# A change to a kernel

A Trainium2 kernel in Tile. Each change is traced through the code before it is run; then its result is given, and at the end why.

## The inputs

From the reference program:

~~~python
kernel_name = 'mk_hybrid_d2_jaxref_r8_54c0f6'
~~~

The reference program's inputs, by name, type and shape:

~~~text
L0_attn_a_x: float32 [4, 1024, 128]
L0_attn_a_Wqkv: float32 [128, 384]
L0_attn_a_bqkv: float32 [384]
L0_attn_a_Wo: float32 [128, 128]
L0_attn_a_bo: float32 [128]
L0_attn_b_Wqkv: float32 [128, 384]
L0_attn_b_bqkv: float32 [384]
L0_attn_b_r_sigma: float32 []
L0_attn_b_Wproj: float32 [128, 128]
L0_attn_b_bproj: float32 [128]
L0_ffn_W: float32 [8, 128, 128]
L0_ffn_b: float32 [8, 128]
L0_ffn_logits: float32 [8]
L0_ffn_u: float32 [8]
L1_attn_a_Wq: float32 [128, 128]
L1_attn_a_Wk: float32 [128, 128]
L1_attn_a_Wv: float32 [128, 128]
L1_attn_a_u: float32 [16, 8]
L1_attn_a_v: float32 [16, 8]
L1_attn_a_Wo: float32 [128, 128]
L1_attn_a_bo: float32 [128]
L1_attn_b_Wq: float32 [128, 128]
L1_attn_b_bq: float32 [128]
L1_attn_b_Wk: float32 [128, 128]
L1_attn_b_bk: float32 [128]
L1_attn_b_Wv: float32 [128, 128]
L1_attn_b_bv: float32 [128]
L1_attn_b_Wo: float32 [128, 128]
L1_attn_b_bo: float32 [128]
L1_ffn_weight: float32 [128, 128]
L1_ffn_disha: float32 [64, 128]
~~~

## The kernel

This version passes the check below. Parts that the changes do not touch are left out, as marked.

~~~python
import math
from contextlib import ExitStack
import numpy as np
import concourse.bass as bass
import concourse.tile as tile
from concourse import mybir
from concourse._compat import with_exitstack
F32 = mybir.dt.float32
F32R = mybir.dt.float32r
BF16 = mybir.dt.bfloat16
I32 = mybir.dt.int32
U32 = mybir.dt.uint32
AF = mybir.ActivationFunctionType
ALU = mybir.AluOpType
AX = mybir.AxisListType
PSUM = bass.MemoryType.PSUM
B, T, C, H, D = 4, 1024, 128, 16, 8
NT = T // 128
SCALE = 1.0 / math.sqrt(D)
NEG = -1.0e30
EPS = 1e-5
L0A, L0B, L1A, L1B = range(4)
UNITS = [(0, 0), (0, 1), (1, 0), (0, 2), (1, 1), (2, 0), (0, 3), (1, 2),
         (2, 1), (3, 0), (1, 3), (2, 2), (3, 1), (2, 3), (3, 2), (3, 3)]
NE = 6
# ... lines 26 to 34 stand in the diff
    ctx.enter_context(tc.manual_schedule())
    cp = ctx.enter_context(tc.tile_pool(name="cp", bufs=1))
    sp = ctx.enter_context(tc.tile_pool(name="sp", bufs=1))
    dp = ctx.enter_context(tc.tile_pool(name="dp", bufs=2, space=bass.MemoryType.DRAM))
    pS = ctx.enter_context(tc.tile_pool(name="pS", bufs=NS, space=PSUM))
    pM = ctx.enter_context(tc.tile_pool(name="pM", bufs=NM, space=PSUM))
    pX = ctx.enter_context(tc.tile_pool(name="pX", bufs=1, space=PSUM))
    ev = ["act"]
    def load(name, shape, src=None, dt=F32):
        t = cp.tile(shape, dt, tag=name, name=name)
        nc.sync.dma_start(t, io[name] if src is None else src)
        return t
    def bc(name, cols):
        t = cp.tile([128, cols], F32, tag=name + "_bc", name=name + "_bc")
        nc.sync.dma_start(t, io[name].partition_broadcast(128) if len(io[name].shape) == 1
                          else io[name].to_broadcast([128, cols]))
        return t
    X = [cp.tile([128, NT, C], F32, tag=f"x{b}", name=f"x{b}") for b in range(B)]
    nc.sync.dma_start(X[0], io["x"][0].rearrange("(t p) c -> p t c", p=128))
    ident = load("ident", [128, 128])
    w0a = load("w0a", [128, 384])
    b0a = load("b0a", [128, 2])
    b0av = bc("b0av", 128)
    for b in range(1, B):
# ... lines 59 to 96 stand in the diff
    w0b = load("w0b", [128, 384])
    b0b = load("b0b", [128, 2])
# ... lines 99 to 108 stand in the diff
    b1b = load("b1b", [128, 4])
    b1bv = bc("b1bv", 128)
    wo1b = load("wo1b", [128, 128])
    bo1b = bc("bo1b", 128)
    def misc():
        return pM.tile([128, 512], F32, tag="mx", name="misc")
    def evac(dst, src, bias=None):
        if ev[0] == "act":
            nc.scalar.activation(dst, src, AF.Identity, bias=0.0 if bias is None else bias, scale=1.0)
        elif bias is None:
            nc.vector.tensor_copy(dst, src)
        else:
            nc.vector.tensor_scalar(dst, src, bias, None, op0=ALU.add)
# ... lines 122 to 138 left out
    def setup_ffn():
        nc.scalar.activation(g1, lu[:, 8:16], AF.Ln)
        nc.scalar.activation(g2, g1, AF.Ln, scale=-1.0)
# ... lines 142 to 151 left out
        nc.vector.tensor_copy(gm[:, 2:3], gi[:, 0:1])
        nc.vector.tensor_copy(gm[:, 3:4], io_p)
        nc.vector.tensor_scalar(gm[:, 1:2], gm[:, 2:3], 128.0, gm[:, 3:4], op0=ALU.mult, op1=ALU.add)
# ... lines 155 to 162 stand in the diff
        m = misc()
        nc.tensor.transpose(m[:, 0:128], ww, ident)
        nc.vector.tensor_tensor(wf1, m[:, 0:128], dd, ALU.add)
    PJ = 880
    SIMPLE = [("ev", 1150), ("pool", 1250)]
    def I(fn, pe=0, post=(), dep=False):
        return fn, pe, list(post), dep
    def ln_items(x, dst):
        st = [None]
        def stats(lo):
            if lo == 0:
                st[0] = (sp.tile([128, NT, 6], F32, tag="st", bufs=2, name="st"),
                         sp.tile([128, NT, 2], F32, tag="mv", bufs=2, name="mv"))
# ... lines 176 to 187 left out
        def norm(lo):
            r = st[1]
            for t in range(lo, lo + 2):
                if ev[0] == "act":
                    nc.scalar.activation(dst[0][:, t, :], x[:, t, :], AF.Identity, bias=r[:, 1, t:t + 1],
                                         scale=r[:, 0, t:t + 1])
                else:
                    nc.vector.tensor_scalar(dst[0][:, t, :], x[:, t, :], r[:, 0, t:t + 1], r[:, 1, t:t + 1],
                                            op0=ALU.mult, op1=ALU.add)
# ... lines 197 to 208 stand in the diff
            evac(dst[0][:, 512 * c:512 * c + 512], m)
        return [I(lambda c=c: go(c), pe=460, post=[("ev", 560)], dep=c == 0) for c in (0, 1)]
    def s512(tag, dt=F32):
        return sp.tile([128, 512], dt, tag=tag, bufs=2 if tag in ("f0", "hi", "lo") else 1, name=tag)
    def split(xf, hi, scr, pat, c, rows=128):
        lo = s512("lo", F32R)
        nc.gpsimd.tensor_tensor(lo[:rows], xf, hi[:rows].bitcast(F32), ALU.subtract)
        for s, part in enumerate(pat):
            nc.sync.dma_start(scr[s][:, 512 * c:512 * c + 512],
                              (hi if part == "h" else lo)[:rows].bitcast(F32))
    def mm(dst, w, rhs):
        nc.tensor.matmul(dst, w, rhs, start=True, stop=True)
# ... lines 221 to 223 left out
        u = U()
        u.l, u.b = l, b
        return u
# ... lines 227 to 238 stand in the diff
                u.A = dp.tile([3, 128, T], F32, tag="as", bufs=2, name="as_")
                u.B = dp.tile([3, 128, T], F32, tag="bs", bufs=2, name="bs_")
                u.sd = sp.tile([128, NT, H], F32, tag="sd", bufs=1, name="sd")
                u.vs = sp.tile([128, NT, C], F32, tag="vs", bufs=1, name="vs")
        items.insert(0, I(alloc))
        def proj(w, c):
            m = misc()
            mm(m, w, xt[0][:, 512 * c:512 * c + 512])
            return m
        def simple(w, bias, scr, pat, c):
            m = proj(w, c)
            f, hi = s512("f0"), s512("hi", F32R)
            evac(f, m, bias)
            evac(hi, m, bias)
            split(f, hi, scr, pat, c)
        def vproj(w, bias, c):
            m = misc()
            for t in range(4):
                mm(m[:, 128 * t:128 * t + 128], xt[0][:, 512 * c + 128 * t:512 * c + 128 * t + 128], w)
            dst = u.V[:, 4 * c:4 * c + 4, :, 0:8]
            src = m.rearrange("p (t h d) -> p t h d", t=4, h=H)
            if bias is None:
                evac(dst, src)
            else:
                nc.vector.tensor_tensor(dst, src, bias.rearrange("p (h d) -> p h d", h=H).unsqueeze(1)
                                        .to_broadcast([128, 4, H, D]), ALU.add)
# ... lines 265 to 303 left out
        else:
# ... lines 305 to 320 left out
            if l == L1A:
                def qa(c):
                    m = proj(w1a[:, 0:128], c)
# ... lines 324 to 329 stand in the diff
                    hold["tab"] = tab(512 * c)
                def qb(c):
                    m = proj(w1a[:, 128:256], c)
                    hold["s"] = s512("f2")
                    evac(hold["s"], m, uv1a[:, 2:3])
                    rot(hold["a"], hold["s"], hold["tab"], u.A, "hlh", c, True)
# ... lines 336 to 363 stand in the diff
                    m = proj(w1b[:, 256 * k:256 * k + 128], c)
                    hold["x"] = s512("f%d" % k)
                    evac(hold["x"], m, b1b[:, 2 * k:2 * k + 1])
# ... lines 367 to 381 left out
        fq, fk, fu = FQ[ring], FK[ring], FU[ring]
# ... lines 383 to 428 left out
    NCH = {L0A: 2, L1A: 3, L1B: 2}
    def b_items(u, g, ring):
        l = u.l
# ... lines 432 to 477 stand in the diff
            m = misc()
            nc.tensor.transpose(m[0:32, 0:128], mq.rearrange("p j h t -> p (j h t)"), ident)
            hi = sp.tile([32, 128], F32R, tag="mhi", bufs=2, name="mhi")
            lo = sp.tile([32, 128], F32R, tag="mlo", bufs=2, name="mlo")
            nc.vector.tensor_scalar(hi, m[0:32, 0:128], -1.0, None, op0=ALU.mult)
            nc.vector.scalar_tensor_tensor(lo, m[0:32, 0:128], -1.0, hi.bitcast(F32), op0=ALU.mult, op1=ALU.subtract)
            ms = dp.tile([2, 32, 128], F32, tag="ms", bufs=4, name="ms")
            nc.sync.dma_start(ms[0], hi.bitcast(F32))
            nc.sync.dma_start(ms[1], lo.bitcast(F32))
            for j in range(2):
                src = ms.rearrange("s (j r) p -> s j (r p)", j=2)[:, j, :]
                nc.sync.dma_start(FQ[ring][64 * j + 32:64 * j + 34].bitcast(F32), src)
# ... lines 490 to 502 stand in the diff
        for qc in range(2):
            kts = list(range(NT))
# ... lines 505 to 513 stand in the diff
        kd = slice(128 * kt, 128 * kt + 128)
        dg = kt - 4 * qc
# ... lines 516 to 540 stand in the diff
        elif l == L1A and dg == 0:
# ... lines 542 to 562 stand in the diff
            for c in range(4):
# ... lines 564 to 584 stand in the diff
                return
            ri = sp.tile([128, 4, 4], F32, tag="ri", bufs=2, name="ri")
            if l == L1A:
# ... lines 588 to 591 left out
                ev = sp.tile([128, 4, 4, 8], F32, tag="ev", bufs=2, name="ev")
# ... lines 593 to 603 left out
    def chain_D(u):
# ... lines 605 to 610 left out
        items = []
# ... lines 612 to 619 left out
        items.append(I(lambda: badd(bo), 0, [("pool", 2400)]))
        ot_l = []
# ... lines 622 to 627 stand in the diff
            items.append(I(lambda: badd(bf0), 0, [("pool", 2400)]))
        items += [I(lambda c=c: outp(xt, wf, c), PJ, [("dve", 640)], not c) for c in range(2)]
# ... lines 630 to 641 stand in the diff
        return "act" if free["act"] <= free["dve"] + evbias[0] else "dve"
    evbias = [0.0]
    def go(fn, pe, post, ready, m):
        ev[0] = pick_ev()
        t = max(free["pe"], ready) if pe else max(ready, free["pe"] if m != "x" else ready)
        if pe:
# ... lines 648 to 654 stand in the diff
            t = max(free[eng], t + HOP) + d
            free[eng] = t
        fn()
        return t
    def alone(v):
        return v + 1 == NQ or us[quarters[v + 1][0]].l == L0B
    csteps = []
    bsteps = []
    qinfo = {}
    cpos = 0.0
# ... lines 665 to 690 stand in the diff
    e_out = 0
    ci, chp = 0, 0
    bi_ = 0
    pend = []
    m_ready = {}
    f_ready = {}
    f_next = 0
# ... lines 698 to 737 stand in the diff
            cand.append((r, 0, "hot"))
        cprog = csteps[ci][3] if ci < len(csteps) else cpos
        if ci < len(csteps):
# ... lines 741 to 769 stand in the diff
                r = max(r, bg_end + HOP)
            if pe:
                r = max(r, xfree[0])
# ... lines 773 to 780 stand in the diff
        if now:
            c = min(now, key=lambda c: c[1])
# ... lines 783 to 788 stand in the diff
            if pe:
                xfree.append(e)
                xfree.pop(0)
# ... lines 792 to 813 stand in the diff
                pend.append((v, i, x, e + HOP))
                chp = 0
                ci += 1
        elif kind == "AV":
            v, i, x, r = pend.pop(0)
# ... lines 819 to 828 stand in the diff
                av_free = t2 + HOP
# ... lines 830 to 843 stand in the diff
                def after2(e, v=v):
                    m_ready[v] = e + 6000.0
                def after1(e, f2=f2, after2=after2):
# ... lines 847 to 863 stand in the diff
        a = np.asarray(a)
        lead = a.shape[:-1]
        a = a.reshape(*lead, 4, 2, 2, 8)
        if flip:
            a = a.reshape(*lead, 4, 2, 2, 2, 4)[..., ::-1, :].reshape(*lead, 4, 2, 2, 8)
        n = len(lead)
        return a.transpose(*range(n), n + 3, n, n + 2, n + 1).reshape(*lead, 128)
    cat = lambda *a: np.ascontiguousarray(np.concatenate(a, axis=-1))
    col = lambda *a: np.ascontiguousarray(np.stack(a, axis=-1))
# ... lines 873 to 877 left out
    d |= {"w0b": cat(P(W[:, :128]), P(W[:, 128:256]), W[:, 256:]),
          "b0b": col(P(bb[:128]), P(bb[128:256])), "b0bv": bb[None, 256:],
          "wo0b": i["L0_attn_b_Wproj"], "bo0b": i["L0_attn_b_bproj"][None],
          "rs": np.asarray(i["L0_attn_b_r_sigma"]).reshape(1, 1),
          "ffw": i["L0_ffn_W"].reshape(1024, 128), "ffb": i["L0_ffn_b"],
# ... lines 883 to 890 stand in the diff
    d |= {"w1b": cat(P(wq), P(wq, True), P(wk), P(wk, True), wv),
          "b1b": col(P(bq), P(bq, True), P(bk), P(bk, True)), "b1bv": i["L1_attn_b_bv"][None],
# ... lines 893 to 901 left out
    bits = (cc.view(np.uint32).astype(np.uint64) + 0x800) & 0xFFFFF000
    hi = bits.astype(np.uint32).view(f32)
# ... lines 904 to 914 stand in the diff
    import concourse.bacc as _bacc
    from concourse.bass_utils import run_bass_kernel_spmd as _run
# ... lines 917 to 927 left out
~~~

## The check

Each version is built for the chip and then run in the instruction-level simulator with its race detector on. The run must end, and the outputs must be finite and agree with the reference within bounds. A version can fail by a data race, a semaphore race, a deadlock, NaN or inf, wrong values, a read of memory that it has not written, or a refusal by the build. The simulator fills memory that was never written with NaN and refuses most reads of bytes that still belong to an earlier tile. Tile gives a tile its slot at its first write; tiles of one tag take their slots in the order in which the code first writes them, while other ready work may be reordered; a deadlock over slots is found when the kernel is built. The race detector takes semaphore waits and drains, with what follows from them, as order. Queue order serves between TensorE's matmuls and transposes, except in the row-tile case below; on another engine it does not order a compute instruction's write after an earlier compute instruction's read, whatever the distance. It also counts as data races, when nothing orders them, two engines on one PSUM bank and 32-partition quadrant, reads included; two matmuls from different row tiles of one tiling mode into one bank and quadrant; and two Pool instructions in which different Q7 cores both read or both write the same 16 partitions, the cores being counted from each operand's start partition. A wait on an engine's compute instruction covers its earlier compute instructions. Most reads of SBUF or PSUM bytes last written under another tensor's name are refused, padding included.

## Change 1, to the kernel above

~~~diff
--- before.py
+++ after.py
@@ -26,9 +26,42 @@
 NS = 3
 NM = 4
 GRP = 1
+PRJ = 0.3
+FILL = True
+FT = 0.6
+MAXF = 8
+BR = 8.0
+LEADC = 5
+KICK = True
 BGAP = 800.0
 LEAD = 9000.0
 HOP = 120.0
+class Gate:
+    P = 4096 / 1.2
+    def __init__(self):
+        self.tick, self.act, self.last, self.warm = 0, 0.0, 0.0, False
+    def at(self, t):
+        while t >= (self.tick + 1) * self.P:
+            self.warm = self.act >= (0.385 if self.warm else 0.765) * self.P
+            self.tick += 1
+            self.last, self.act = self.act, 0.0
+    def load(self, t):
+        self.at(t)
+        return (self.last + self.act) / (self.P + t - self.tick * self.P)
+    def run(self, t, ns, rows):
+        while ns > 0:
+            self.at(t)
+            d = min(ns, 214.0)
+            ns -= d
+            d *= 1.0 if self.warm else 2.0
+            end = (self.tick + 1) * self.P
+            a = min(d, end - t)
+            self.act += a * rows
+            t += d
+            if d > a:
+                self.at(t)
+                self.act += (d - a) * rows
+        return t
 @with_exitstack
 def tile_hybrid(ctx: ExitStack, tc: tile.TileContext, io: dict, units=UNITS):
     nc = tc.nc
@@ -59,38 +92,46 @@
         nc.sync.dma_start(X[b], io["x"][b].rearrange("(t p) c -> p t c", p=128))
     idb = cp.tile([128, 128], BF16, tag="idb", name="idb")
     nc.vector.tensor_copy(idb, ident)
-    sel = load("sel", [128, 36])
+    zb = cp.tile([128, 9], BF16, tag="zb", name="zb")
+    nc.vector.memset(zb, 0.0)
     ones16 = load("ones16", [128, 16])
+    k512 = cp.tile([128, 1], F32, tag="k512", name="k512")
+    npow = cp.tile([128, NT], F32, tag="npow", name="npow")
+    nc.gpsimd.memset(npow, -0.5)
     mb_a = cp.tile([128, 512], BF16, tag="mb_a", name="mb_a")
     mb_l1 = cp.tile([128, 512], BF16, tag="mb_l1", name="mb_l1")
-    nc.gpsimd.memset(mb_a, 0.0)
-    nc.gpsimd.memset(mb_l1, 0.0)
     mc_a = cp.tile([128, 128], BF16, tag="mc_a", name="mc_a")
     mc_l1 = cp.tile([128, 129], BF16, tag="mc_l1", name="mc_l1")
     mc_u = cp.tile([128, 2, 128], BF16, tag="mc_u", name="mc_u")
-    for m in (mc_a, mc_l1, mc_u):
-        nc.gpsimd.memset(m, 0.0)
-    for m, pattern, base, mult in ((mb_a[:, 0:128], [[1, 128]], 0, -1), (mb_l1[:, 128:256], [[-1, 128]], 0, 1),
-                                   (mb_l1[:, 256:384], [[1, 128]], -2, -1), (mb_l1[:, 384:385], [[0, 1]], 126, -1),
-                                   (mc_a, [[-1, 128]], 0, 1),
-                                   (mc_l1[:, 0:1], [[0, 1]], -1, 1), (mc_l1[:, 1:129], [[1, 128]], 0, -1),
-                                   (mc_u, [[0, 2], [-1, 128]], -2, 1)):
-        nc.gpsimd.affine_select(m, m, pattern=pattern, compare_op=ALU.is_ge, fill=NEG, base=base,
-                                channel_multiplier=mult)
-    npow = cp.tile([128, NT], F32, tag="npow", name="npow")
-    nc.gpsimd.memset(npow, -0.5)
+    def masks(*parts):
+        for m, pattern, base, mult in parts:
+            nc.gpsimd.affine_select(m, m, pattern=pattern, compare_op=ALU.is_ge, fill=NEG, base=base,
+                                    channel_multiplier=mult)
+    def setup_masks(l1):
+        for m in (mb_l1, mc_l1, mc_u) if l1 else (mb_a, mc_a):
+            nc.gpsimd.memset(m, 0.0)
+        if l1:
+            masks((mb_l1[:, 128:256], [[-1, 128]], 0, 1), (mb_l1[:, 256:384], [[1, 128]], -2, -1),
+                  (mb_l1[:, 384:385], [[0, 1]], 126, -1), (mc_l1[:, 0:1], [[0, 1]], -1, 1),
+                  (mc_l1[:, 1:129], [[1, 128]], 0, -1), (mc_u, [[0, 2], [-1, 128]], -2, 1))
+        else:
+            masks((mb_a[:, 0:128], [[1, 128]], 0, -1), (mc_a, [[-1, 128]], 0, 1))
     FQ = [cp.tile([128, 2, T], F32R, tag=f"fq{i}", name=f"fq{i}") for i in range(3)]
     FK = [cp.tile([128, 2, T], F32R, tag=f"fk{i}", name=f"fk{i}") for i in range(3)]
     FU = [cp.tile([128, 2, T], F32R, tag=f"fu{i}", name=f"fu{i}") for i in range(3)]
-    for t in FQ + FU:
-        nc.gpsimd.memset(t.bitcast(F32), 0.0)
-    fki = sp.tile([128, 1024], F32, tag="e", bufs=6, name="fki")
+    nc.vector.memset(FQ[0].bitcast(F32), 0.0)
+    fki = sp.tile([128, 1024], F32, tag="e", bufs=NE, name="fki")
     for j in range(2):
         nc.sync.dma_start(fki[64 * j + 32:64 * j + 64, :], io["fki"])
-    for i in range(3):
+    fk_set = set()
+    def setup_fk(i):
+        fk_set.add(i)
+        if i:
+            nc.gpsimd.memset(FQ[i].bitcast(F32), 0.0)
         for j in range(2):
+            r = slice(64 * j + 32, 64 * j + 64)
             for hp in range(2):
-                nc.vector.tensor_copy(FK[i][64 * j + 32:64 * j + 64, hp, :], fki[64 * j + 32:64 * j + 64, :])
+                nc.vector.tensor_copy(FK[i][r, hp, :], fki[r, :])
     av = cp_av = pX.tile([128, 512], F32, tag="av", name="av")
     nc.vector.memset(av, 0.0)
     wo0a = load("wo0a", [128, 128])
@@ -99,10 +140,8 @@
     wo0b = load("wo0b", [128, 128])
     b0bv, bo0a, bo0b = bc("b0bv", 128), bc("bo0a", 128), bc("bo0b", 128)
     rs = bc("rs", 1)
-    w1a = load("w1a", [128, 384])
-    w1at = load("w1at", [128, 384])
+    w1a = load("w1a", [128, 512])
     uv1a = load("uv1a", [128, 3])
-    u1a = bc("u1a", 128)
     wo1a = load("wo1a", [128, 128])
     bo1a = bc("bo1a", 128)
     w1b = load("w1b", [128, 640])
@@ -155,8 +194,8 @@
         nc.vector.tensor_copy(off, gm[:, 1:3])
         nc.gpsimd.indirect_dma_start(wf0, None, io["ffw"], bass.IndirectOffsetOnAxis(off[:, 0:1], 0))
         nc.gpsimd.indirect_dma_start(bf0, None, io["ffb"], bass.IndirectOffsetOnAxis(off[:, 1:2], 0))
-        ww = sp.tile([128, 128], F32, tag="e", bufs=6, name="ww")
-        dd = sp.tile([128, 128], F32, tag="e", bufs=6, name="dd")
+        ww = sp.tile([128, 128], F32, tag="e", bufs=NE, name="ww")
+        dd = sp.tile([128, 128], F32, tag="e", bufs=NE, name="dd")
         nc.sync.dma_start(ww, io["f1w"])
         nc.sync.dma_start(dd[0:64, :], io["f1d"])
         nc.sync.dma_start(dd[64:128, :], io["f1d"])
@@ -197,12 +236,10 @@
         return ([I(lambda t=t: stats(t), post=[("dve", 560)], dep=t == 0) for t in (0, 2, 4, 6)]
                 + [I(rstd, post=[("pool", 500), ("dve", 100)], dep=True)]
                 + [I(lambda t=t: norm(t), post=[("ev", 800)], dep=t == 0) for t in (0, 2, 4, 6)])
-    def tr_items(src, dst, pad=False):
+    def tr_items(src, dst):
         def go(c):
             if c == 0:
-                dst.append(sp.tile([128, T + 2], F32, tag="xt", bufs=2, name="xt"))
-                if pad:
-                    nc.gpsimd.memset(dst[0][:, T:T + 2], 0.0)
+                dst.append(sp.tile([128, T], F32, tag="xt", bufs=2, name="xt"))
             m = misc()
             for t in range(4):
                 nc.tensor.transpose(m[:, 128 * t:128 * t + 128], src[0][:, 4 * c + t, :], ident)
@@ -227,12 +264,12 @@
     def chain_A(u):
         l, b = u.l, u.b
         xn, xt = [], []
-        items = ln_items(X[b], xn) + tr_items(xn, xt, pad=(l == L1A))
+        items = ln_items(X[b], xn) + tr_items(xn, xt)
         def alloc():
-            u.V = sp.tile([128, NT, H, 9], F32, tag="v", bufs=2, name="v")
+            u.V = sp.tile([128, NT, H, 9], F32, tag="v", bufs=3, name="v")
             nc.gpsimd.memset(u.V[:, :, :, 8:9], 1.0)
-            u.qs = dp.tile([4, 128, T], F32, tag="qs", bufs=3, name="qs")
-            u.ks = dp.tile([4, 128, T], F32, tag="ks", bufs=3, name="ks")
+            u.qs = dp.tile([4, 128, T], F32, tag="qs", bufs=4, name="qs")
+            u.ks = dp.tile([4, 128, T], F32, tag="ks", bufs=4, name="ks")
             if l == L0B:
                 u.kn = dp.tile([2, 2, 16, T], F32, tag="kn", bufs=3, name="kn")
             if l == L1A:
@@ -324,6 +361,7 @@
                     hold["a"] = s512("f1")
                     evac(hold["a"], m, uv1a[:, 1:2])
                     f, hi = s512("f0"), s512("hi", F32R)
+                    hold["q"] = f
                     evac(f, m, uv1a[:, 0:1])
                     evac(hi, m, uv1a[:, 0:1])
                     split(f, hi, u.qs, "hlhl", c)
@@ -336,28 +374,50 @@
                     hold["tab"] = tab(T + 512 * c)
                 def qc(c):
                     rot(hold["a"], hold["s"], hold["tab"], u.B, "hlh", c, True)
-                def token(t):
+                def ka(c):
+                    m = proj(w1a[:, 256:384], c)
+                    f, hi = s512("f0"), s512("hi", F32R)
+                    evac(f, m)
+                    evac(hi, m)
+                    split(f, hi, u.ks, "hhll", c)
+                    pr = hold["pr"] = s512("f3")
+                    nc.gpsimd.tensor_tensor(pr[:, 0:511], hold["q"][:, 0:511], f[:, 1:512], ALU.mult)
+                    if c:
+                        nc.gpsimd.memset(pr[:, 511:512], 0.0)
+                        nc.gpsimd.tensor_copy(k512, f[:, 0:1])
+                    else:
+                        nc.gpsimd.tensor_tensor(pr[:, 511:512], hold["q"][:, 511:512], k512, ALU.mult)
+                def dots(c):
                     m = misc()
-                    s0 = 128 * t
-                    mm(m[:, 0:128], xt[0][:, s0:s0 + 128], w1at[:, 0:128])
-                    mm(m[:, 128:384], xt[0][:, s0 + 1:s0 + 129], w1at[:, 128:384])
-                    q = sp.tile([128, 128], F32, tag="qt", bufs=2, name="qt")
-                    nc.vector.tensor_tensor(q, m[:, 0:128], u1a, ALU.add)
-                    nc.vector.tensor_tensor(q, m[:, 128:256], q, ALU.mult)
-                    nc.vector.tensor_reduce(u.sd[:, t, :], q.rearrange("p (h d) -> p h d", h=H), AX.X, ALU.add)
-                    evac(u.vs[:, t, :], m[:, 256:384])
+                    for t in range(4):
+                        mm(m[:, 16 * t:16 * t + 16], hold["pr"][:, 128 * t:128 * t + 128], ones16)
+                    evac(u.sd[:, 4 * c:4 * c + 4, :], m[:, 0:64].rearrange("p (t h) -> p t h", t=4))
+                def values(c):
+                    m = misc()
+                    for t in range(4):
+                        mm(m[:, 128 * t:128 * t + 128], xt[0][:, 512 * c + 128 * t:512 * c + 128 * t + 128],
+                           w1a[:, 384:512])
+                    evac(u.V[:, 4 * c:4 * c + 4, :, 0:8], m.rearrange("p (t h d) -> p t h d", t=4, h=H))
+                    f = s512("f%d" % (1 + c)).rearrange("p (t c) -> p t c", t=4)
+                    evac(f, m.rearrange("p (t c) -> p t c", t=4))
+                    nc.sync.dma_start(u.vs[0:127, 4 * c:4 * c + 4, :], f[1:128])
+                    if c:
+                        nc.sync.dma_start(u.vs[127:128, 3:7, :], f[0:1])
+                        nc.sync.dma_start(u.vs[127:128, 7, :], u.A[0, 127:128, 0:128])
+                    else:
+                        nc.sync.dma_start(u.vs[127:128, 0:3, :], f[0:1, 1:4, :])
                 def last():
                     sdl = u.sd[:, NT - 1, :]
                     nc.gpsimd.affine_select(sdl, sdl, pattern=[[0, H]], compare_op=ALU.is_ge, fill=NEG,
                                             base=126, channel_multiplier=-1)
-                for c in range(2):
+                for c in (1, 0):
                     items += [I(lambda c=c: qa(c), PJ, [("ev", 1650), ("pool", 1250)], True),
-                              I(lambda c=c: simple(w1a[:, 256:384], None, u.ks, "hhll", c), PJ, SIMPLE),
+                              I(lambda c=c: ka(c), PJ, [("ev", 1100), ("pool", 2500)]),
+                              I(lambda c=c: dots(c), 380, [("ev", 110)], True),
                               I(lambda c=c: qb(c), PJ, [("ev", 600), ROT]),
                               I(lambda c=c: qc(c), 0, [ROT])]
                 for c in range(2):
-                    items.append(I(lambda c=c: vproj(w1at[:, 256:384], None, c), PJ, [("ev", 560)]))
-                items += [I(lambda t=t: token(t), 650, [("dve", 600), ("ev", 300)]) for t in range(NT)]
+                    items.append(I(lambda c=c: values(c), PJ, [("ev", 1120)]))
                 items.append(I(last, 0, [("pool", 150)], True))
             else:
                 def ra(k, c):
@@ -432,46 +492,42 @@
         F = (FQ[ring], FU[ring])
         fk = FK[ring]
         raw = [None]
-        def one(hp, qt, ci, chunk):
+        def one(hp, qt, ci, chunk, j):
             if raw[0] is None:
                 raw[0] = sp.tile([128, 2, 2, NT, NCH[l]], F32, tag="raw", bufs=2, name="raw")
                 if l == L0A:
                     nc.gpsimd.memset(raw[0], -3.0e38)
-            ps = []
             runs = []
             for i, (f, k) in enumerate(chunk):
                 if runs and runs[-1][0] == f and runs[-1][1] + runs[-1][2] == k:
                     runs[-1][2] += 1
                 else:
                     runs.append([f, k, 1, i])
-            for j in range(2):
-                ps.append(pM.tile([128, 512], F32, tag="mx", name="mx"))
+            ps = pM.tile([128, 512], F32, tag="mx", name="mx")
+            acc, w = raw[0][:, j, hp, qt, ci:ci + 1], 128 * len(chunk)
+            r = slice(64 * j, 64 * j + 64)
             for f, k, n, at in runs:
-                for j in range(2):
-                    r = slice(64 * j, 64 * j + 64)
-                    nc.tensor.matmul(ps[j][:, 128 * at:128 * (at + n)], F[f][r, hp, 128 * qt:128 * qt + 128],
-                                     fk[r, hp, 128 * k:128 * (k + n)], start=at == 0, stop=True,
-                                     skip_group_check=True)
-            for j in range(2):
-                acc, w = raw[0][:, j, hp, qt, ci:ci + 1], 128 * len(chunk)
-                if ci == 0 and l != L1B:
-                    lo = 128 if l == L1A and qt < NT - 1 else 0
-                    mk = (mb_a if l == L0A else mb_l1)[:, lo:lo + w]
-                    mx = sp.tile([128, 512], BF16, tag="scr", bufs=1, name="scr")
-                    nc.vector.tensor_tensor_reduce(mx[:, 0:w], ps[j][:, 0:w], mk, 1.0, -3.0e38, ALU.add, ALU.max, acc)
-                else:
-                    nc.vector.tensor_reduce(acc, ps[j][:, 0:w], AX.X, ALU.max)
+                nc.tensor.matmul(ps[:, 128 * at:128 * (at + n)], F[f][r, hp, 128 * qt:128 * qt + 128],
+                                 fk[r, hp, 128 * k:128 * (k + n)], start=at == 0, stop=True, skip_group_check=True)
+            if ci == 0 and l != L1B:
+                lo = 128 if l == L1A and qt < NT - 1 else 0
+                mk = (mb_a if l == L0A else mb_l1)[:, lo:lo + w]
+                mx = sp.tile([128, 512], BF16, tag="scr", bufs=1, name="scr")
+                nc.vector.tensor_tensor_reduce(mx[:, 0:w], ps[:, 0:w], mk, 1.0, -3.0e38, ALU.add, ALU.max, acc)
+            else:
+                nc.vector.tensor_reduce(acc, ps[:, 0:w], AX.X, ALU.max)
         items = []
         for hp in range(2):
             for qt in range(NT):
                 for ci, ch in enumerate(chunks_b(l, qt)):
-                    items.append((len(ch), lambda hp=hp, qt=qt, ci=ci, ch=ch: one(hp, qt, ci, ch)))
+                    for j in range(2):
+                        items.append((len(ch), lambda hp=hp, qt=qt, ci=ci, ch=ch, j=j: one(hp, qt, ci, ch, j)))
         def fin1():
             mq = sp.tile([128, 2, 2, NT], F32, tag="mq", bufs=3, name="mq")
             raw.append(mq)
             nc.vector.tensor_reduce(mq, raw[0], AX.X, ALU.max)
             if l == L1A:
-                sdq = u.sd[:, :, 4 * g:4 * g + 4].rearrange("p t (h j) -> p j h t", h=2)
+                sdq = u.sd[:, :, 4 * g:4 * g + 4].rearrange("p t (j h) -> p j h t", h=2)
                 nc.vector.tensor_tensor(mq, mq, sdq, ALU.max)
         def fin2():
             mq = raw[1]
@@ -490,13 +546,13 @@
                 if l == L1A:
                     nc.sync.dma_start(FU[ring][64 * j + 32:64 * j + 34].bitcast(F32), src)
             if l == L1A:
-                sdq = u.sd[:, :, 4 * g:4 * g + 4].rearrange("p t (h j) -> p j h t", h=2)
+                sdq = u.sd[:, :, 4 * g:4 * g + 4].rearrange("p t (j h) -> p j h t", h=2)
                 ed = sp.tile([128, 2, 2, NT], F32, tag="ed", bufs=3, name="ed")
                 nc.gpsimd.tensor_tensor(ed, sdq, mq, ALU.subtract)
                 nc.scalar.activation(ed, ed, AF.Exp, scale=SCALE)
                 u.ed[g] = ed
         return items, fin1, fin2
-    def c_steps(u, g, ring, alone):
+    def c_steps(u, g, ring):
         l = u.l
         scale = 1.0 if l == L0B else SCALE
         out = []
@@ -505,9 +561,9 @@
             if l == L0A:
                 kts = [k for k in range(NT - 1, -1, -1) if k >= 4 * qc]
             for kt in kts:
-                out.append(one_step(u, g, ring, alone, qc, kt, kt == kts[0], kt == kts[-1], scale))
+                out.append(one_step(u, g, ring, qc, kt, kt == kts[0], kt == kts[-1], scale))
         return out
-    def one_step(u, g, ring, alone, qc, kt, first, last, scale):
+    def one_step(u, g, ring, qc, kt, first, last, scale):
         l = u.l
         fq, fk, fu = FQ[ring], FK[ring], FU[ring]
         q0 = 512 * qc
@@ -516,25 +572,29 @@
         w = min(512, 128 * (dg + 1)) if l == L0A else 512
         diag = l != L1B and l != L0B and 0 <= dg < 4
         st = {}
-        def scores(pieces, ps, mk, at, order):
-            for step in order:
-                if step == "m":
-                    for j in range(2):
-                        nc.tensor.matmul(ps[j][:, at:at + mk.shape[1]], idb, mk, start=order[0] == "m", stop=True,
-                                         skip_group_check=True)
-                    continue
-                for f, h, q, a, n in pieces:
-                    for j in range(2):
-                        r = slice(64 * j, 64 * j + 64)
-                        nc.tensor.matmul(ps[j][:, a:a + n], fk[r, h, kd], f[r, h, q],
-                                         start=order[0] == "s" and a == 0, stop=True, skip_group_check=True)
-        def virt():
-            ps = [pS.tile([128, 512], F32, tag="s", name="s") for _ in range(2)]
-            e = st[2] = sp.tile([128, 2, 256], F32, tag="evt", bufs=2, name="evt")
+        def psum(from_m):
+            if from_m:
+                return pM.tile([128, 512], F32, tag="mx", name="s")
+            return pS.tile([128, 512], F32, tag="s", name="s")
+        def scores(pieces, ps, j, mk, at, mask_first):
+            def add_mask():
+                nc.tensor.matmul(ps[:, at:at + mk.shape[1]], idb, mk, start=mask_first, stop=True,
+                                 skip_group_check=True)
+            if mk is not None and mask_first:
+                add_mask()
+            r = slice(64 * j, 64 * j + 64)
+            for f, h, q, a, n in pieces:
+                nc.tensor.matmul(ps[:, a:a + n], fk[r, h, kd], f[r, h, q], start=a == 0 and not (mask_first and mk is not None),
+                                 stop=True, skip_group_check=True)
+            if mk is not None and not mask_first:
+                add_mask()
+        def virt(j, from_m):
+            ps = psum(from_m)
+            if j == 0:
+                st[2] = sp.tile([128, 2, 256], F32, tag="evt", bufs=2, name="evt")
             dq = slice(q0 + 128 * dg, q0 + 128 * dg + 128)
-            scores([(fu, h, dq, 128 * h, 128) for h in range(2)], ps, mc_u.rearrange("p a b -> p (a b)"), 0, "ms")
-            for j in range(2):
-                nc.scalar.activation(e[:, j, :], ps[j][:, 0:256], AF.Exp, scale=scale)
+            scores([(fu, h, dq, 128 * h, 128) for h in range(2)], ps, j, mc_u.rearrange("p a b -> p (a b)"), 0, j == 0)
+            nc.scalar.activation(st[2][:, j, :], ps[:, 0:256], AF.Exp, scale=scale)
         at, mk = 0, None
         if l == L0A and 0 <= dg < 4:
             at, mk = 128 * dg, mc_a
@@ -542,21 +602,20 @@
             mk = mc_l1[:, 1:129]
         elif l == L1A and 0 < dg <= 4:
             at, mk = 128 * dg - 1, mc_l1[:, 0:129 if dg < 4 else 1]
-        order = ("s", "s") if mk is None else ("sm", "ms") if l == L1A and dg < 4 else ("ms", "sm")
-        def S(hp):
-            ps = [pM.tile([128, 512], F32, tag="mx", name="s") if alone and hp
-                  else pS.tile([128, 512], F32, tag="s", name="s") for _ in range(2)]
-            e = st[hp] = sp.tile([128, 2, 512], F32, tag="e", bufs=NE, name="e")
+        def S(hp, j, from_m):
+            ps = psum(from_m)
+            if j == 0:
+                st[hp] = sp.tile([128, 2, 512], F32, tag="e", bufs=NE, name="e")
+            e = st[hp]
             nu = 128 * min(4, max(dg, 0)) if l == L1A else 0
             pieces = []
             if nu:
                 pieces.append((fu, hp, slice(q0, q0 + nu), 0, nu))
             if nu < w:
                 pieces.append((fq, hp, slice(q0 + nu, q0 + w), nu, w - nu))
-            scores(pieces, ps, mk, at, order[hp])
-            for j in range(2):
-                nc.scalar.activation(e[:, j, 0:w], ps[j][:, 0:w], AF.Exp, scale=scale)
-            if l == L1A and diag:
+            scores(pieces, ps, j, mk, at, j == 0)
+            nc.scalar.activation(e[:, j, 0:w], ps[:, 0:w], AF.Exp, scale=scale)
+            if l == L1A and diag and j:
                 d = e[:, :, 128 * dg:128 * dg + 128]
                 nc.gpsimd.tensor_tensor(d, d, st[2][:, :, 128 * hp:128 * hp + 128], ALU.add)
         def AV():
@@ -564,21 +623,22 @@
                 nc.tensor.matmul(av[32 * c:32 * c + 9, 0:w], u.V[:, kt, 4 * g + c, :], st[c // 2][:, c % 2, 0:w],
                                  start=first, stop=last, skip_group_check=True, tile_position=(0, 32 * c))
         mw = 0 if mk is None else mk.shape[1]
-        subs = [(lambda h=h: S(h), w, h, 850 if l == L1A and diag else 0, order[h], mw) for h in range(2)]
+        subs = [(lambda m, h=h, j=j: S(h, j, m), w, h, j, 850 if l == L1A and diag and j else 0, mw)
+                for h in range(2) for j in range(2)]
         if l == L1A and diag:
-            subs.insert(0, (virt, 256, 2, 0, "ms", 256))
+            subs[0:0] = [(lambda m, j=j: virt(j, m), 256, 2, j, 0, 256) for j in range(2)]
         return w, subs, AV, first, qc if last else None
     def norm_item(u, g, qc):
         l = u.l
         if g == 0 and qc == 0:
-            u.O = sp.tile([128, NT, C], F32, tag="o", bufs=2, name="o")
-        ot = sp.tile([128, 512], F32, tag="ot", bufs=2, name="ot")
+            u.O = sp.tile([128, NT, C], F32, tag="o", bufs=1, name="o")
+        ot = sp.tile([128, 512], F32, tag="ot", bufs=1, name="ot")
         evac(ot, av)
         def rest():
             m = misc()
             for t in range(4):
-                mm(m[:, 36 * t:36 * t + 36], ot[:, 128 * t:128 * t + 128], sel)
-            src = m[:, 0:144].rearrange("p (t h e) -> p t h e", t=4, h=4)
+                nc.tensor.transpose(m[:, 128 * t:128 * t + 128], ot[:, 128 * t:128 * t + 128], ident)
+            src = m.rearrange("p (t h e) -> p t h e", t=4, h=4)
             dst = u.O[:, 4 * qc:4 * qc + 4, 32 * g:32 * g + 32].rearrange("p t (h d) -> p t h d", h=4)
             if l == L0B:
                 nc.vector.tensor_copy(dst, src[:, :, :, 0:8])
@@ -622,6 +682,7 @@
         items.append(I(lambda: ot_l.append(u.O)))
         items += tr_items(ot_l, ott)
         items += [I(lambda c=c: outp(ott, wo, c), PJ, [("dve", 640)], not c) for c in range(2)]
+        first, items = items, []
         xn, xt = [], []
         items += ln_items(x, xn) + tr_items(xn, xt)
         if l in (L0A, L0B):
@@ -630,12 +691,13 @@
         if l == L1B:
             items.append(I(lambda: nc.sync.dma_start(io["out"][b].rearrange("(t p) c -> p t c", p=128), x), 0, (),
                            True))
-        return items
+        return first, items
     us = [unit_new(l, b) for l, b in units]
     for u in us:
         u.ed = {}
     quarters = [(n, g) for n in range(len(us)) for g in range(4)]
     NQ = len(quarters)
+    clock = Gate()
     free = {"pe": 0.0, "act": 0.0, "dve": 0.0, "pool": 0.0}
     mode = [None]
     def pick_ev():
@@ -648,7 +710,7 @@
             if mode[0] != m:
                 t += 107.0 if m == "k64" else 0.0
                 mode[0] = m
-            t += pe
+            t = clock.run(t, pe, 0.5 if m == "k64" else 1.0)
             free["pe"] = t
         for eng, d in post:
             eng = ev[0] if eng == "ev" else eng
@@ -665,26 +727,30 @@
     cstart = {}
     for v, (n, g) in enumerate(quarters):
         u = us[n]
-        st = c_steps(u, g, v % 3, alone(v))
+        st = c_steps(u, g, v % 3)
         cstart[v] = cpos
         for i, x in enumerate(st):
             csteps.append((v, i, x, cpos))
-            cpos += x[0] + (128.0 if len(x[1]) == 3 else 0.0)
+            cpos += x[0] + (128.0 if len(x[1]) == 6 else 0.0)
         if u.l != L0B:
             bi, f1, f2 = b_items(u, g, v % 3)
             qinfo[v] = [bi, f1, f2]
     cstart[NQ] = cpos
-    lead = 5 * 512.0
-    for v, (n, g) in enumerate(quarters):
-        if v in qinfo:
-            bi = qinfo[v][0]
-            lo = (cstart[v - 1] if v else 0.0) - lead
-            hi = cstart[v] - lead
-            tot = sum(b for b, _ in bi)
-            acc = 0
-            for i, (b, fn) in enumerate(bi):
-                bsteps.append((v, i, len(bi), b, fn, lo + (hi - lo) * acc / tot))
-                acc += b
+    due, end = {}, cpos
+    for v in reversed(sorted(qinfo)):
+        tot = sum(b for b, _ in qinfo[v][0])
+        end = min(end, cstart[v] - LEADC * 512.0)
+        lo = max(end - tot * 256.0 / BR, cstart[max(v - 2, 0)] if v else -1e9)
+        hi = max(end, lo)
+        acc = 0
+        due[v] = []
+        for b, fn in qinfo[v][0]:
+            due[v].append(lo + (hi - lo) * acc / tot)
+            acc += b
+        end = lo
+    for v in sorted(qinfo):
+        bi = qinfo[v][0]
+        bsteps += [(v, i, len(bi), b, fn, due[v][i]) for i, (b, fn) in enumerate(bi)]
     sfree = [0.0] * NS
     xfree = [0.0] * NM
     efree = [0.0] * NE
@@ -698,40 +764,74 @@
     c_done = {}
     av_left = {v: sum(1 for x in csteps if x[0] == v) for v in range(NQ)}
     av_free = 0.0
+    av_open = False
+    nfill = [0]
     hot = []
     fins = []
-    bgq = []
+    bgq, urgent = [], []
     bg_end = 0.0
     bg_last = -1e9
     chain_done = {}
     unit_avdone = {}
     def push(items, tag=None, start=0.0):
         for k, it in enumerate(items):
-            bgq.append((it, start if k == 0 else 0.0, tag if k == len(items) - 1 else None))
-    push(chain_A(us[0]), 0)
+            bgq.append((it, start if k == 0 else 0.0, tag if k == len(items) - 1 else None, k))
+    def push_front(n, start):
+        d1, d2 = chain_D(us[n])
+        urgent.extend((it, start if k == 0 else 0.0, None, k) for k, it in enumerate(d1))
+        k = next((i for i, x in enumerate(bgq) if x[3] == 0), len(bgq))
+        bgq[k:k] = [(it, 0.0, None, i) for i, it in enumerate(d2)]
+    def run_bg(ready):
+        nonlocal bg_end, bg_last
+        (fn, pe, post, dep), start, tag, _ = (urgent or bgq).pop(0)
+        e = go(fn, pe, post, ready, "full" if pe else "x")
+        if pe:
+            xfree.append(free["pe"] + HOP + sum(d for eng, d in post if eng in ("ev", "dve")))
+            xfree.pop(0)
+        bg_end = max(bg_end, e)
+        bg_last = free["pe"]
+        if tag is not None:
+            chain_done[tag] = bg_end
+    first = chain_A(us[0])
+    first[10:10] = [I(lambda: setup_masks(False), post=[("pool", 1500)]),
+                    I(lambda: setup_fk(0), post=[("dve", 2400)])]
+    push(first, 0)
+    for i in range(1, 3):
+        push([I(lambda i=i: setup_fk(i), post=[("dve", 2400), ("pool", 2000)])])
+    push([I(lambda: setup_masks(True), post=[("pool", 2500)])])
+    push([I(lambda t=t: nc.gpsimd.memset(t.bitcast(F32), 0.0), post=[("pool", 2000)]) for t in FU])
+    pushed = 1
+    def may_start(k):
+        l, b = units[k]
+        before = [i for i in range(k) if units[i][1] == b and units[i][0] == l - 1]
+        before += [i for i in range(k) if l == L1A and units[i][0] == l]
+        return all(i < ndone for i in before + [k - 3])
+    ndone = 0
+    if len(us) > 1 and may_start(1):
+        push(chain_A(us[1]), 1)
+        pushed = 2
     push([I(setup_ffn, 200, [("act", 1500), ("dve", 500), ("dve", 300)], False)])
-    if len(us) > 1:
-        push(chain_A(us[1]), 1)
-    pushed = 2
     norms_left = {n: 8 for n in range(len(us))}
     norm_end = {}
-    ndone = 0
     while True:
         while ndone < len(us) and norms_left[ndone] == 0:
-            push(chain_D(us[ndone]), None, norm_end[ndone] + HOP)
-            if pushed < len(us):
+            push_front(ndone, norm_end[ndone] + HOP)
+            ndone += 1
+            while pushed < len(us) and may_start(pushed):
                 push(chain_A(us[pushed]), pushed)
                 pushed += 1
-            ndone += 1
         while f_next < NQ:
             n, g = quarters[f_next]
-            if n not in chain_done or (f_next >= 3 and av_left[f_next - 3] > 0):
+            if n not in chain_done or f_next % 3 not in fk_set or (f_next >= 3 and av_left[f_next - 3] > 0):
                 break
             load_F(us[n], g, f_next % 3)
             extra = 4000.0 if us[n].l == L1A else 0.0
             f_ready[f_next] = max(free["pe"], chain_done[n] + 2500.0) + 7000.0 + extra
             f_next += 1
         t = free["pe"]
+        clock.at(t)
+        cold = KICK and not clock.warm
+        grp_n = 2 if cold else GRP
         cand = []
         if hot:
             r = hot[0][0]
@@ -741,29 +841,31 @@
             v, i, x, _ = csteps[ci]
             l = us[quarters[v][0]].l
             ok = (v in m_ready) if l != L0B else (v in f_ready)
-            if ok and (e_out < NE or x[1][chp][2] == 2):
-                r = max(xfree[1] if x[1][chp][2] == 1 and alone(v) else sfree[1],
-                        m_ready[v] if l != L0B else f_ready[v], free["act"] - 2200.0)
+            if ok and (e_out < NE or x[1][chp][2] == 2 or x[1][chp][3]):
+                tile_free = min(sfree[0], xfree[0]) if alone(v) else sfree[0]
+                r = max(tile_free, m_ready[v] if l != L0B else f_ready[v], free["act"] - 2200.0)
                 pr = 1 if free["act"] - t < 1100.0 else 3
+                if x[1][chp][3]:
+                    pr = min(pr, PRJ)
                 cand.append((r, pr, "S"))
         if pend:
             v, i, x, r = pend[0]
             if x[3]:
                 r = max(r, av_free)
             grp = mode[0] == "av"
-            pr = 0.5 if grp else (2 if len(pend) >= GRP or e_out >= NE - 1 or ci >= len(csteps) else 4)
-            if grp or len(pend) >= GRP or e_out >= NE - 1 or x[4] is not None or ci >= len(csteps):
+            pr = 0.5 if grp else (2 if len(pend) >= grp_n or e_out >= NE - 1 or ci >= len(csteps) else 4)
+            if grp or len(pend) >= grp_n or e_out >= NE - 1 or x[4] is not None or ci >= len(csteps):
                 cand.append((r, pr, "AV"))
             else:
                 cand.append((max(r, t + 400.0), 6, "AV"))
         if bi_ < len(bsteps):
             v, i, cnt, blk, fn, due = bsteps[bi_]
             if v in f_ready:
-                r = max(f_ready[v], xfree[1], free["dve"] - 1300.0)
-                pr = 0.4 if due <= cprog else 5
+                r = max(f_ready[v], xfree[0], free["dve"] - 1300.0)
+                pr = (0.4 if due <= cprog or i % 2 else 5) if not cold else 7
                 cand.append((r, pr, "B"))
-        if bgq:
-            it, start, tag = bgq[0]
+        if urgent or bgq:
+            it, start, tag, _ = (urgent or bgq)[0]
             fn, pe, post, dep = it
             r = start
             if dep:
@@ -773,8 +875,9 @@
             for eng, d in post:
                 if eng == "pool":
                     r = max(r, free["pool"] - 1500.0)
-            r = max(r, bg_last + BGAP)
-            cand.append((r, 1.2 if pe else 0.2, "bg"))
+            if not cold:
+                r = max(r, bg_last + BGAP)
+            cand.append((r, 0.2 if not pe else 0.9 if urgent else 1.2, "bg"))
         if not cand:
             break
         now = [c for c in cand if c[0] <= t]
@@ -783,6 +886,14 @@
         else:
             c = min(cand, key=lambda c: (c[0], c[1]))
         kind = c[2]
+        n = min(int((c[0] - t) / 216.0), MAXF)
+        if FILL and n > 0 and av_open and clock.load(t) < FT:
+            free["pe"] = clock.run(t, 216.0 * n, 1.0)
+            nfill[0] += n
+            mode[0] = "k64"
+            for _ in range(n):
+                nc.tensor.matmul(av[0:9, 0:512], zb, mb_a, start=False, stop=False, skip_group_check=True,
+                                 tile_position=(0, 0))
         if kind == "hot":
             r, fn, pe, post, after = hot.pop(0)
             e = go(fn, pe, post, r, "full")
@@ -792,22 +903,23 @@
             after(e)
         elif kind == "S":
             v, i, x, _ = csteps[ci]
-            fn, w, what, pl, order, mw = x[1][chp]
+            fn, w, what, j, pl, mw = x[1][chp]
             l = us[quarters[v][0]].l
             evbias[0] = 1500.0 if l in (L1A, L1B) else -1500.0 if l == L0B else 0.0
             d = w / 1.2 + 51
-            if order == "ms":
+            from_m = alone(v) and xfree[0] < sfree[0]
+            if mw and j == 0:
                 mode[0] = "m"
-            go(fn, 2 * (216.0 * w + 214.0 * mw) / 512 + 4, [("act", d)] * 2, c[0], "k64")
-            if order == "sm":
+            go(lambda: fn(from_m), (216.0 * w + 214.0 * mw) / 512 + (54 if mw and j == 0 else 2), [("act", d)], c[0], "k64")
+            if mw and j:
                 mode[0] = "m"
             e = free["act"]
-            pool = xfree if what == 1 and alone(v) else sfree
-            pool += [e - d + HOP, e + HOP]
-            del pool[:2]
+            pool = xfree if from_m else sfree
+            pool.append(e + HOP)
+            pool.pop(0)
             if pl:
                 e = free["pool"] = max(free["pool"], e + HOP) + pl
-            if what != 2:
+            if what != 2 and j == 0:
                 e_out += 1
             chp += 1
             if chp == len(x[1]):
@@ -819,10 +931,13 @@
             w, subs, AV, first, last = x
             n, g = quarters[v]
             e = go(AV, 916.0 * w / 512, [], c[0], "av")
+            av_open = last is None
             e_out -= 2
             av_left[v] -= 1
             if last is not None:
                 ev[0] = pick_ev()
+                while urgent and g == 0:
+                    run_bg(free["pe"])
                 rest = norm_item(us[n], g, last)
                 t2 = max(free[ev[0]], e + HOP) + 520
                 free[ev[0]] = t2
@@ -830,14 +945,13 @@
                 def after(e, n=n):
                     norms_left[n] -= 1
                     norm_end[n] = e
-                hot.append((t2 + HOP, rest, 500, [("dve", 700)], after))
+                hot.append((t2 + HOP, rest, 470, [("dve", 700)], after))
         elif kind == "B":
             v, i, cnt, blk, fn, due = bsteps[bi_]
             d = 65 + 133.3 * blk
-            e = go(fn, 2 * 54.0 * blk, [("dve", d), ("dve", d)], c[0], "k64")
-            xfree.append(e - d + HOP)
+            e = go(fn, 54.0 * blk, [("dve", d)], c[0], "k64")
             xfree.append(e + HOP)
-            del xfree[:2]
+            xfree.pop(0)
             bi_ += 1
             if i == cnt - 1:
                 _, f1, f2 = qinfo[v]
@@ -847,17 +961,7 @@
                     hot.insert(0, (e + HOP, f2, 60, [("dve", 300)], after2))
                 hot.append((e, f1, 0, [("dve", 250)], after1))
         else:
-            it, start, tag = bgq.pop(0)
-            fn, pe, post, dep = it
-            e = go(fn, pe, post, c[0], "full" if pe else "x")
-            if pe:
-                free_at = free["pe"] + HOP + sum(d for eng, d in post if eng in ("ev", "dve"))
-                xfree.append(free_at)
-                xfree.pop(0)
-            bg_end = max(bg_end, e)
-            bg_last = free["pe"]
-            if tag is not None:
-                chain_done[tag] = bg_end
+            run_bg(c[0])
     assert ci == len(csteps) and not pend and bi_ == len(bsteps) and not hot
 def _layout(i):
     def P(a, flip=False):
@@ -883,8 +987,8 @@
           "logits": i["L0_ffn_logits"][None], "u": i["L0_ffn_u"][None]}
     wq, wk, wv = i["L1_attn_a_Wq"], i["L1_attn_a_Wk"], i["L1_attn_a_Wv"]
     u, v = i["L1_attn_a_u"].reshape(128), i["L1_attn_a_v"].reshape(128)
-    d |= {"w1a": cat(P(wq), P(wq, True), P(wk)), "w1at": cat(wq, wk, wv),
-          "uv1a": col(P(u), P(v), P(v, True)), "u1a": u[None],
+    d |= {"w1a": cat(P(wq), P(wq, True), P(wk), wv),
+          "uv1a": col(P(u), P(v), P(v, True)),
           "wo1a": i["L1_attn_a_Wo"], "bo1a": i["L1_attn_a_bo"][None]}
     wq, wk, wv = i["L1_attn_b_Wq"], i["L1_attn_b_Wk"], i["L1_attn_b_Wv"]
     bq, bk = i["L1_attn_b_bq"], i["L1_attn_b_bk"]
@@ -904,11 +1008,6 @@
     lo = (cc - hi).astype(f32)
     d["fki"] = np.concatenate([np.ones((2, T), f32), np.zeros((6, T), f32), hi, hi, lo])
     d["ident"] = np.eye(128, dtype=f32)
-    sel = np.zeros((128, 36), f32)
-    for c in range(4):
-        for e in range(9):
-            sel[32 * c + e, 9 * c + e] = 1
-    d["sel"] = sel
     d["ones16"] = np.tile(np.eye(16, dtype=f32), (8, 1))
     return {k: np.ascontiguousarray(a) for k, a in d.items()}
 def kernel(**inputs):
~~~

### Trace

1. Hunks in order.
   - Constants and a `Gate` clock model, pure Python.
   - `sel` removed; `zb`, `k512` added; `npow` moved; masks built in `setup_masks`; FQ/FU/FK setup moved into queue items, except the memset of `FQ[0]`; `fki` stays in tag `e`.
   - `w1a` widened to 512 columns; `w1at`, `u1a` removed.
   - `ww`, `dd` use `NE`; `xt` loses two columns.
   - `v` bufs 3, `qs`/`ks` bufs 4.
   - L1A: `ka`, `dots`, `values` replace `token`, with new tag `f3` use; chunks run as (1, 0).
   - B and C steps handle one j each; masks go first for j=0 and last for j=1.
   - `sdq` becomes `(j h)`.
   - `o` and `ot` bufs 1; `rest` transposes with `ident`.
   - `chain_D` is split; `urgent`, `push_front`, `may_start`, fill matmuls into `av`.

2. Space. Bytes per partition: removed 144 (`sel`), 1536 (`w1at`), 512 (`u1a`), 16 (`xt`), 4096 (`o`), 2048 (`ot`), 1024 (`qt`). Added 512 (`w1a`), 4608 (`v`), at most 2048 (`f3`), about 22 small. The net is a reduction, padding aside. PSUM stays 3 + 4 + 1 = 8 banks.

3. Masks and first writes. `setup_masks(False)` and `setup_fk(0)` are inserted at index 10 of the first chain: alloc, 4 stats, rstd, 4 norm make exactly 10. Both precede `chain_done[0]`, so `mb_a`, `mc_a`, FK[0] are written before quarter 0. Rings 1 and 2 are held by `f_next % 3 not in fk_set`, and `FQ[i]` is zeroed inside `setup_fk` before `load_F` writes rows. FU zeroing and `setup_masks(True)` lie in `bgq` ahead of chain_A(1); L1A first appears at unit 5. `mb_l1[:, 0:128]` keeps its memset zeros, as in the old list of parts.

4. Tag `e`. Could `fki`, `ww`, `dd` block an `e` tile? `fki` is read by `setup_fk(2)`. S for quarter 0 waits on B: per hp 36 blocks, two hp, two j, 144 blocks × 133 ns ≈ 19 µs, after an f_ready at least 9.5 µs past the chain, then 6000 more. `setup_fk(1)` and `(2)` have no dependence and lie next in `bgq`, with priority 0.2. They come first. `setup_ffn` now follows chain_A(1). Were it emitted with `e_out` at 5 or 6, `dd` would lack a slot. About 35 µs is available, with the 800 ns gap waived while cold, and a chain is about 20 items. If it did run late, S is held to `free["act"] - 2200`, about one step ahead, so `e_out` is mostly 4 or less. A small risk remains, since the exact emission point is not computable from printed lines.

5. Split scores. For j=0 with a mask: mask `start=True`, then pieces with `start = a == 0 and not (...)` = False; masked columns add, others overwrite because the mask's start cleared the bank. For j=1: the first piece has a=0 and start True, the second piece overwrites on clear bits, the mask adds. With `mk` None the first piece starts. The Trainium skill, page "PSUM — Partial Sum Buffer", gives this rule for the bits. As before, each PSUM tile holds only one 64-row tile plus the full-array mask, which is another tiling mode, so no two row tiles of one mode meet in one PSUM tile. `e` is allocated at j=0 and the j=1 step is allowed at any `e_out`; the Pool add on `st[2]` happens at j=1, when both virtual halves exist.

6. Fill matmuls. `nc.tensor.matmul(av[0:9, 0:512], zb, mb_a, start=False...)`. Could this corrupt the sum or clash with the evacuation? It is gated by `av_open = last is None`, so at least one AV with start has covered quadrant 0. The first L0A step is kt=7: qc=0 gives dg=7, w=512; qc=1 gives dg=3, w=512; all columns have bits set. The value added is 0 × (0 or -1e30), finite in bf16, hence ±0. After the last AV the gate is False, so no fill is emitted between the group's end and `evac(ot, av)`. Operands are SBUF bf16, shapes [128,9] and [128,512]; output is one bank. It closes.

7. `dots` head order. `P` transposes (g, x1, x2, d) into column 16d + 4g + 2·x2 + x1. `ones16` sums rows by p mod 16, giving 4g + 2·x2 + x1. The former natural order 4g + 2·x1 + x2 read as `(h j)` had h=x1, j=x2; `(j h)` on the new order gives j=x2, h=x1. Same meaning.

8. Token shift. `pr[:, i]` = (q+u)[i]·k[i+1] for i ≤ 510. Chunk 1 runs first and copies its column 0 (token 512) to `k512`; chunk 0 then uses it at i=511. Chunk 1's column 511 is zero and `last` puts NEG at partition 127 of tile 7 (126 − p < 0). `f0` has two buffers: q from `qa`, k from `ka`; no printed item between them takes a third. Urgent items may come between; their printed parts use `xt` and `misc`.

9. Could `f3` meet `hold["tab"]`, live from `qa` to `qb`? With one buffer that would be a cycle. The body of `tab` and `rot` is left out, so nothing is concluded. `pr` itself is consumed in `dots` before `qb`.

10. `values`. Rows 0:127 of `u.vs` take `f[1:128]`. Row 127 of tiles 3..6 takes tokens 512, 640, 768, 896 for c=1; tiles 0..2 take 128, 256, 384 for c=0. Tile 7 row 127 takes a row of `u.A`, written earlier by `qb` on both chunks; its weight is exp of NEG, zero, and the filler is finite. Every byte of `vs` is written. `f1` and `f2` are free, as both `qc` calls precede.

11. Normalisation. `ot` transposed gives column 128t + 32c + e, which matches `p (t h e)` with e=32; the printed reader takes 0:8. Unused rows of `av` hold the initial memset zeros, since matmuls leave inactive rows' data alone. `ot` with one buffer: `rest` is hot with priority 0, and the next evacuation is at least four steps later.

12. `o` with one buffer. The reader is the transpose in D1. Unit n's D1 is pushed once its norms are emitted, and `while urgent and g == 0: run_bg(...)` empties it before unit n+1 takes `u.O`. It closes.

13. Slot counts under `may_start`. chain_A(k) needs k−3 < ndone, so V is held by k−2, k−1, k: three. `qs`/`ks` have four. `sd`, `vs` with one buffer wait for every earlier L1A unit. X[b] is safe because D2 is inserted before any later-appended chain_A. `xt`: one interrupted chain plus one `ott`, two slots. D2(0) could precede `setup_ffn` only if that were still queued after all of unit 0, which the times in step 4 exclude. At ndone = k every condition holds, so no chain is left unpushed. `ed` with three buffers needs v−3's `rest` earlier; `hot` is FIFO and `load_F` waits on `av_left[v-3]`.

14. Python names. The S tuple has six fields, matching `len(x[1]) == 6` for steps with virtual pieces. `due` is rebound only after `bsteps` is built; `n` in the fill is rebound before use in AV.

15. Weighing. No fault is established. The riskiest new access is the fill into `av`, closed by `av_open = last is None` together with the zero `zb`. The residual risks are an `e` slot cycle around `setup_ffn` and the unseen tag of `tab`. The forecast is that the version passes.

Verdict before the run: it passes the check (chance of passing: 80 in 100).

### Result

The version passed the check.

## Why change 1 passed

A near version deadlocked:

~~~text
DeadlockException: Deadlock detected!
Tile o_31984 (needed by I-32017, InstTensorTensor from kernel.py::658) is waiting for a slot of tag 'o' (without tag= or offset=, a tile's tag is its name) of pool 'sp' (bufs=1); all of that tag's slots are held by o_29095.
Tile mx_32063 (needed by I-32064, InstMatmult from kernel.py::510) is waiting for a slot of tag 'mx' (without tag= or offset=, a tile's tag is its name) of pool 'pM' (bufs=4); all of that tag's slots are held by mx_32021, mx_32032, mx_32036, mx_32053.
If the tiles on a line above must be live at the same time, raise bufs= for their tag or give some of them another tag.
  line 1014, in kernel: with tile.TileContext(nc) as tc:
~~~

From that version to this one (the hunks that bear on the fault; 2 others are left out):

~~~diff
--- before.py
+++ after.py
@@ -683,4 +683,5 @@
         items += tr_items(ot_l, ott)
         items += [I(lambda c=c: outp(ott, wo, c), PJ, [("dve", 640)], not c) for c in range(2)]
+        first, items = items, []
         xn, xt = [], []
         items += ln_items(x, xn) + tr_items(xn, xt)
@@ -691,5 +692,5 @@
             items.append(I(lambda: nc.sync.dma_start(io["out"][b].rearrange("(t p) c -> p t c", p=128), x), 0, (),
                            True))
-        return items
+        return first, items
     us = [unit_new(l, b) for l, b in units]
     for u in us:
@@ -768,5 +769,5 @@
     hot = []
     fins = []
-    bgq = []
+    bgq, urgent = [], []
     bg_end = 0.0
     bg_last = -1e9
@@ -775,5 +776,21 @@
     def push(items, tag=None, start=0.0):
         for k, it in enumerate(items):
-            bgq.append((it, start if k == 0 else 0.0, tag if k == len(items) - 1 else None))
+            bgq.append((it, start if k == 0 else 0.0, tag if k == len(items) - 1 else None, k))
+    def push_front(n, start):
+        d1, d2 = chain_D(us[n])
+        urgent.extend((it, start if k == 0 else 0.0, None, k) for k, it in enumerate(d1))
+        k = next((i for i, x in enumerate(bgq) if x[3] == 0), len(bgq))
+        bgq[k:k] = [(it, 0.0, None, i) for i, it in enumerate(d2)]
+    def run_bg(ready):
+        nonlocal bg_end, bg_last
+        (fn, pe, post, dep), start, tag, _ = (urgent or bgq).pop(0)
+        e = go(fn, pe, post, ready, "full" if pe else "x")
+        if pe:
+            xfree.append(free["pe"] + HOP + sum(d for eng, d in post if eng in ("ev", "dve")))
+            xfree.pop(0)
+        bg_end = max(bg_end, e)
+        bg_last = free["pe"]
+        if tag is not None:
+            chain_done[tag] = bg_end
     first = chain_A(us[0])
     first[10:10] = [I(lambda: setup_masks(False), post=[("pool", 1500)]),
@@ -799,5 +816,5 @@
     while True:
         while ndone < len(us) and norms_left[ndone] == 0:
-            push(chain_D(us[ndone]), None, norm_end[ndone] + HOP)
+            push_front(ndone, norm_end[ndone] + HOP)
             ndone += 1
             while pushed < len(us) and may_start(pushed):
@@ -848,6 +865,6 @@
                 pr = (0.4 if due <= cprog or i % 2 else 5) if not cold else 7
                 cand.append((r, pr, "B"))
-        if bgq:
-            it, start, tag = bgq[0]
+        if urgent or bgq:
+            it, start, tag, _ = (urgent or bgq)[0]
             fn, pe, post, dep = it
             r = start
@@ -920,4 +937,6 @@
             if last is not None:
                 ev[0] = pick_ev()
+                while urgent and g == 0:
+                    run_bg(free["pe"])
                 rest = norm_item(us[n], g, last)
                 t2 = max(free[ev[0]], e + HOP) + 520
~~~

The easiest place to break was tag `o`, cut to `bufs=1`. Unit n's `u.O` is read by the transposes in the first half of `chain_D`; unit n+1 takes the only slot when its first `rest()` writes `u.O`. The readers of the old tile must therefore not stand behind work that waits for that write; emitting them all earlier is one way. Here `push_front` puts that half in `urgent`, and `while urgent and g == 0: run_bg(free["pe"])` empties it before `norm_item` runs for a unit's first quarter.

The near version appended the whole of `chain_D` to `bgq`, behind any `chain_A` items already queued, with no drain. Its message says `o_31984`, needed by `I-32017` (InstTensorTensor), waits while `o_29095` holds the only slot. That instruction is likely the write to `dst` in `rest()`. The second line shows matmul `I-32064` waiting for `mx_32063` with all four `mx` slots held, likely in part by tiles whose readers stand behind the blocked write. The old unit's transposes, which also need `misc()`, likely come later still, so nothing frees `o_29095`.

The deciding rule comes from the message and the code: in a hand-ordered schedule, a one-slot tag needs the old tile's last reader emitted before any work on that reader's engine that depends on the new tile's first write. Tile found the cycle while building, so that version gives no program for a chip.

The trace in hindsight. The forecast was right. Step 12 decided it: it names the reader of `u.O`, the split and the drain loop.

Step 13 is false in "`hot` is FIFO": `f2` enters by `hot.insert(0, ...)`. The `ed` order still holds, since `f1` is appended behind the earlier `rest` and `f2` appears only after `f1`.

Step 14 is false in "six fields, matching `len(x[1]) == 6`": `x[1]` is the list `subs`, 4 entries or 6 with the virtual pair; the tuple's six fields are a separate count.

Step 4 rested on estimated times and step 9 on the left-out `tab` and `rot`. The pass settles both doubts for this build: no slot cycle arose on `e` or `f3`.

To carry over. When a change cuts a tag to one buffer in a hand-ordered Tile schedule, find the old tile's last reader and the line that forces it to be emitted before the next tile's first write, especially when background work is queued separately.
